# A change to a kernel

A Trainium2 kernel in raw Bass. Each change is traced through the code before it is run; then its result is given, and at the end why.

## The inputs

The reference program's inputs, by name, type and shape:

~~~text
x: float32 [16, 128, 128]
ctx_1024: float32 [16, 128, 128]
L0_xattn_Wq: float32 [16, 128, 64]
L0_xattn_Wk: float32 [16, 128, 64]
L0_xattn_Wv: float32 [16, 128, 64]
L0_xattn_Wo: float32 [1024, 128]
L0_ffn_w_gate: float32 [352, 128]
L0_ffn_w_up: float32 [352, 128]
L0_ffn_w_down: float32 [128, 352]
L1_xattn_Wq: float32 [128, 1024]
L1_xattn_Wk: float32 [128, 1024]
L1_xattn_Wv: float32 [128, 1024]
L1_xattn_Wk_ip: float32 [128, 1024]
L1_xattn_Wv_ip: float32 [128, 1024]
L1_xattn_Wo: float32 [1024, 128]
L1_xattn_bo: float32 [128]
L1_ffn_rw1: float32 [128, 512]
L1_ffn_rb1: float32 [512]
L1_ffn_rw2: float32 [512, 8]
L1_ffn_rb2: float32 [8]
L1_ffn_w1: float32 [8, 128, 512]
L1_ffn_b1: float32 [8, 512]
L1_ffn_w2: float32 [8, 512, 128]
L1_ffn_b2: float32 [8, 128]
~~~

## The kernel

This version passes the check below. Parts that the changes do not touch are left out, as marked.

~~~python
import math
from contextlib import ExitStack
import concourse.bass as bass
from concourse import mybir
ALU = mybir.AluOpType
ACT = mybir.ActivationFunctionType
AX_X = mybir.AxisListType.X
F32 = mybir.dt.float32
F32R = mybir.dt.float32r
I32 = mybir.dt.int32
U32 = mybir.dt.uint32
P = 128
B, S, D = 16, 128, 128
H, HD = 16, 64
INNER = H * HD
PAIR = 2
GROUPS = B // PAIR
HB = 4
BLOCKS = H // HB
STEPS = BLOCKS * 2
# ... lines 21 to 24 left out
QB = 16
E, HID, TOPK = 8, 512, 2
KT_HID = HID // P
QUAD = 4
# ... lines 29 to 35 left out
L1_W = {"Wq": 0, "Wk": 1024, "Wv": 2048, "Wk_ip": 3072, "Wv_ip": 4096}
# ... lines 37 to 42 left out
PARTS = [(0, PAIR), (PAIR, PAIR), (QUAD, QUAD), (2 * QUAD, QUAD), (3 * QUAD, QUAD)]
UNITS = [(0, QUAD), (QUAD, QUAD), (2 * QUAD, QUAD), (3 * QUAD, PAIR), (3 * QUAD + PAIR, PAIR)]
# ... lines 45 to 53 left out
def build_program(nc, x, ctx_in, L0_Wq, L0_Wk, L0_Wv, L0_Wo, w_gate, w_up, w_down,
# ... lines 55 to 57 left out
    def sem(name):
        return keep.enter_context(nc.semaphore(name))
# ... lines 60 to 63 left out
    with keep:
        x_sb = sbuf("x_sb", [P, B, D])
# ... lines 66 to 81 left out
        Wo = [sbuf("Wo0", [P, INNER // P, D], F32, mem), None]
# ... lines 83 to 91 left out
        Wo[1] = sbuf("Wo1", [P, INNER // P, D])
        bo2 = sbuf("bo2", [1, PAIR, D])
        big_raw = sbuf("big_raw", [P, L1_COLS])
# ... lines 95 to 104 left out
        rstd = sbuf("rstd", [P, B], F32, mem)
        stats = sbuf("stats", [P, B, 6], F32, mem)
        mean_var = sbuf("mean_var", [P, B, 2], F32, mem)
        setup_gap = sbuf("setup_gap", [P, 4096 - 3680 - 9 * B], F32, mem)
        xn_sb = [sbuf(f"xn_sb{i}", [P, QUAD, D], F32, mem) for i in range(2)]
# ... lines 110 to 126 left out
        NQ = PAIR * FF
        q_xn = sbuf("q_xn", [P, NQ], F32, mem)
        q_c = sbuf("q_c", [P, NQ], F32, mem)
        q_scale = [sbuf(f"q_scale{i}", [P, 3, NQ // QB], F32, mem) for i in range(2)]
# ... lines 131 to 197 left out
        pf = psum_banks(["pf0", "pf1"], mem)
# ... lines 199 to 207 left out
        py = psum_banks(["py0", "py1"], mem)
        px = psum_banks(["px0", "px1"], mem)
        mem.close()
        s_x = [sem(f"x_loaded{p}") for p in range(len(PARTS))]
        s_ctx = [sem(f"ctx_loaded{p}") for p in range(len(PARTS))]
        s_w0 = [sem(f"w0_loaded{j}") for j in range(6)]
        s_big1 = sem("l1_raw_loaded")
        s_small = sem("small_loaded")
        s_wo0 = sem("l0_wo_loaded")
        s_const = sem("constants")
        s_split0_hi = sem("l0_hi_ready")
        s_split0_lo = sem("l0_lo_ready")
        s_ctxp = sem("ctx_transposed")
        s_ctx_hi = sem("ctx_hi_ready")
        s_ctx_lo = sem("ctx_lo_ready")
        s_split1 = sem("l1_split")
        s_fz = sem("ffn_pad_zeroed")
        s_fw = [sem(f"ffn_w_loaded{i}") for i in range(3)]
        s_bigm = sem("moe_raw_loaded")
        s_w2 = sem("w2_loaded")
        s_splitm = sem("moe_split")
        s_out = sem("out_stored")
        s_w1 = sem("w1_loaded")
        s_blank = sem("slots_blank")
        s_slots = sem("slot_rows_cleared")
        s_sent = sem("early_rows_sent")
        s_sent_late = sem("late_rows_sent")
        s_xt = [sem(f"tile_loaded{i}") for i in range(RING)]
        s_ysc = [sem(f"tile_scattered{i}") for i in range(YB)]
        s_y = [sem(f"y_loaded{q}") for q in range(QUADS)]
        class Chain:
            def __init__(self, eng, name):
                self.eng, self.sem, self.n = eng, sem(name), 0
            def mark(self, ins):
                ins.then_inc(self.sem, 1)
                self.n = self.n + 1
            def need(self):
                self.eng.wait_ge(self.sem, self.n)
            def link(self, ins):
                ins.then_inc(self.sem, 1)
                self.n = self.n + 1
                self.eng.wait_ge(self.sem, self.n)
        def wait_pos(eng, s, n):
            if not isinstance(n, int) or n > 0:
                eng.wait_ge(s, n)
        MS = {k: sem(f"m_{k}") for k in
# ... lines 254 to 256 left out
        SS = {k: sem(k) for k in
# ... lines 258 to 263 left out
        NG = 2 * GROUPS
# ... lines 265 to 280 left out
        def d_at(N):
            for d, at in enumerate(D_AT):
                if N in at:
                    return {"s": 4 + at.index(N), "d": d}
            return {"s": None, "d": None}
        def routes(N):
            return [(u, N - at) for u, at in enumerate(ROUTE_FROM) if 0 <= N - at <= 4]
        def ffn_at(N):
            idle = {"s": None, "n": None, "a": None, "c": None}
            if FFN_FROM <= N < FFN_TO:
                u, before = (N - FFN_FROM) * 4 // 5, (N - FFN_FROM - 1) * 4 // 5
                if u == before:
                    return idle
                F = u // STEPS
                return {"s": u % STEPS, "n": F if F < GROUPS else None, "a": F - 1 if 0 <= F - 1 < GROUPS else None,
                        "c": F - 2 if 0 <= F - 2 < GROUPS else None}
            return idle
        def trunk(eng, step):
            def at(G, s):
                N = G * STEPS + s
                step(G, G % GROUPS, s, G // GROUPS, 1 if G > GROUPS else 0, first=G == 0, last=G == NG - 1,
                     nxt=1 if G >= GROUPS - 1 else 0, f=ffn_at(N), fd=d_at(N))
            for N in range(TAIL):
                G = min(N // STEPS, NG - 1)
                at(G, N - G * STEPS)
            return lambda N: at(NG - 1, N - (NG - 1) * STEPS)
        def three_pass(pe, psum, w, w_cols, act_hi, act_lo, start=True, stop=True):
            hi, lo = w
# ... lines 309 to 315 stand in the diff
        def span(p):
# ... lines 317 to 328 stand in the diff
            b0, nb = PARTS[p]
            return t[:, b0 // PAIR:(b0 + nb) // PAIR, :, :].rearrange("p g s b -> p g b s")
        def ctx_psum(p):
            nb = PARTS[p][1]
            return pf[1][:, 0:nb * S].rearrange("p (g b s) -> p g b s", g=nb // PAIR, b=PAIR)
        def xn_psum(p):
            nb = PARTS[p][1]
            return pf[0][:, 0:nb * S].rearrange("p (b s) -> p b s", b=nb)
        def w0_half(j):
            return j % 3, slice(j // 3 * (INNER // 2), (j // 3 + 1) * (INNER // 2))
        def part_transpose(pe, p):
            b0, nb = PARTS[p]
# ... lines 341 to 349 stand in the diff
            pe.wait_ge(NS["xn"], p + 1)
            for b in range(nb):
                ins = nc.tensor.transpose(pf[0][:, b * S:(b + 1) * S], xn_sb[p % 2][:, b, :], ident[:, :])
            ins.then_inc(NS["xnT"], 1)
        def part_high(act, p):
            act.wait_ge(s_ctxp, p + 1)
            nc.scalar.activation(ctx_view(ctxT_hi, p), ctx_psum(p), ACT.Copy).then_inc(s_ctx_hi, 1)
            act.wait_ge(NS["xnT"], p + 1)
            nc.scalar.activation(xnT_hi[:, span(p), :], xn_psum(p), ACT.Copy).then_inc(NS["hi"], 1)
        def w0_high(act, j):
            i, cols = w0_half(j)
            act.wait_ge(s_w0[j], 16)
            nc.scalar.activation(l0_hi[:, i, cols], w_raw[i][:, cols], ACT.Copy).then_inc(s_split0_hi, 1)
        def setup_tensor(pe):
            pe.wait_ge(s_const, 2)
            part_transpose(pe, 0)
# ... lines 366 to 372 stand in the diff
            dve.wait_ge(s_x[p], 16)
            for b in range(b0, b0 + nb):
                ins = nc.vector.bn_stats(stats[:, b, :], x_sb[:, b, :])
            ins.then_inc(norm_chain, 1)
            dve.wait_ge(norm_chain, 2 * p + 1)
            for b in range(b0, b0 + nb):
                ins = nc.vector.bn_aggr(mean_var[:, b, :], stats[:, b, :])
            ins.then_inc(norm_chain, 1)
            dve.wait_ge(norm_chain, 2 * p + 2)
            nc.vector.tensor_scalar(rstd[:, span(p)], mean_var[:, span(p), 1], EPS, None,
                                    ALU.add).then_inc(NS["stats"], 1)
# ... lines 384 to 390 stand in the diff
            ins.then_inc(NS["xn"], 1)
        def part_low(dve, p):
            dve.wait_ge(s_ctx_hi, p + 1)
            nc.vector.tensor_tensor(ctx_view(ctxT_lo, p), ctx_psum(p), ctx_view(ctxT_hi, p).bitcast(F32),
                                    ALU.subtract).then_inc(s_ctx_lo, 1)
            dve.wait_ge(NS["hi"], p + 1)
            nc.vector.tensor_tensor(xnT_lo[:, span(p), :], xn_psum(p), xnT_hi[:, span(p), :].bitcast(F32),
                                    ALU.subtract).then_inc(NS["lo"], 1)
        def w0_low(dve, j):
            i, cols = w0_half(j)
            dve.wait_ge(s_split0_hi, j + 1)
            nc.vector.tensor_tensor(l0_lo[:, i, cols], w_raw[i][:, cols], l0_hi[:, i, cols].bitcast(F32),
                                    ALU.subtract).then_inc(s_split0_lo, 1)
        def setup_vector(dve):
            statistics(dve, 0)
# ... lines 406 to 443 stand in the diff
        def trunk_tensor(pe):
            def project_q(m, g, hb, lay):
                wait_pos(pe, SS["k_copied"], m)
                if lay == 0:
                    pe.wait_ge(NS["lo"], part_of(g) + 1)
# ... lines 449 to 456 left out
            def project_k(m, g, hb, lay):
                wait_pos(pe, SS["v_copied"], m - 1)
                if lay == 0:
                    pe.wait_ge(s_ctx_lo, part_of(g) + 1)
# ... lines 461 to 469 left out
            def project_v(m, G, hb, lay, last):
                if hb == 0:
                    pe.wait_ge(SS["ctx_staged"], G + 1)
# ... lines 473 to 486 left out
            def slot(s, n, a, c):
# ... lines 488 to 496 left out
                if s == 0 and a is not None:
                    pe.wait_ge(SS["xq"], a + 1)
                    if isinstance(a, int) and a == 0:
                        pe.wait_ge(NS["lo"], len(PARTS))
                        pe.wait_ge(s_ctx_lo, len(PARTS))
                        pe.wait_ge(SS["w_lo"], 2)
                        pe.wait_ge(SS["w_hi"], 3)
# ... lines 504 to 507 left out
                if s == 3 and c is not None:
# ... lines 509 to 513 left out
                    ins.then_inc(SS["down"], 1)
                if s in (4, 6) and a is not None:
                    i = s // 2 - 2
                    if i == 0:
                        pe.wait_ge(SS["loA"], a + 1)
                        wait_pos(pe, SS["x_ffn"], a)
# ... lines 520 to 540 left out
            def router_up(u, k):
                b0, nb = UNITS[u]
# ... lines 543 to 546 left out
                pe.wait_ge(SS["loD"], (b0 + nb) // PAIR)
# ... lines 548 to 555 left out
                three_pass(pe, bank[:, 0:nb * S], (rw_hi, rw_lo), slice(k * P, (k + 1) * P),
                           xnT_hi[:, b0:b0 + nb, :], xnT_lo[:, b0:b0 + nb, :]).then_inc(MS["rh"], 1)
# ... lines 558 to 618 left out
            def step(G, g, s, lay, prev, first=False, last=False, nxt=None, f=None, fd=None):
# ... lines 620 to 623 left out
                if s < STEPS:
# ... lines 625 to 629 left out
                    if par == 0:
# ... lines 631 to 633 left out
                        else:
                            wait_pos(pe, SS["shifted"], g * STEPS + s)
# ... lines 636 to 647 left out
                if s < STEPS:
                    if par == 1:
                        project_v(m, G, hb, lay, last and hb == BLOCKS - 1)
                    elif hb + 1 < BLOCKS:
                        project_q(m + 1, g, hb + 1, lay)
                        project_k(m + 1, g, hb + 1, lay)
                    elif not last:
                        if nxt != lay:
                            pe.wait_ge(s_split1, 2 * GROUPS)
                        if nxt == 1:
# ... lines 658 to 668 stand in the diff
                    route_mid(u, t)
                if (s >= 2 or not first) and s - 2 < STEPS:
                    pe.wait_ge(SS["probs_ready"], n - 1)
                    wait_pos(pe, SS["pT_copied"], n - 2)
# ... lines 673 to 681 left out
                if s % 2 == 0 and (s >= 4 or not first) and s < STEPS + 4:
                    mr = G * BLOCKS + (s - 4) // 2
# ... lines 684 to 696 left out
                if s % 2 == 1 and (s >= 5 or not first) and s < STEPS + 4:
# ... lines 698 to 701 left out
                    if first and s == 5:
                        pe.wait_ge(s_wo0, 16)
# ... lines 704 to 728 left out
        def trunk_scalar(act):
# ... lines 730 to 739 left out
            def mean_square(g, which, src, name):
                act.wait_ge(SS["center" + name], g + 1)
                wait_pos(act, SS["rstd" + name], 2 * g - 1)
# ... lines 743 to 746 left out
            def high(g, bank, name):
                act.wait_ge(SS["t" + name], g + 1)
                nc.scalar.activation(xnT_hi[:, bass.ds(g * PAIR, PAIR), :],
                                     bank[:, 0:PAIR * S].rearrange("p (b s) -> p b s", b=PAIR),
                                     ACT.Copy).then_inc(SS["hi" + name], 1)
# ... lines 752 to 756 left out
            def slot(s, n, a, c):
# ... lines 758 to 762 left out
                if s == 2 and c is not None:
                    for b in range(PAIR):
                        act.wait_ge(SS["hT"], PAIR * c + b + 1)
                        if b == 0:
                            wait_pos(act, SS["down"], c)
# ... lines 768 to 810 left out
            def step(G, g, s, lay, prev, first=False, last=False, nxt=None, f=None, fd=None):
                n = G * STEPS + s
                if s < STEPS:
                    hb, par = s // 2, s % 2
                    m = G * BLOCKS + hb
# ... lines 816 to 820 left out
                if s < STEPS:
# ... lines 822 to 830 left out
                        for j in range(HB):
                            ins = nc.scalar.activation(scores[s % 4][:, j, :], scores[s % 4][:, j, :], ACT.Exp,
                                                       bias=neg_max[:, s % 4, 0, j:j + 1])
                    else:
# ... lines 835 to 845 stand in the diff
                if (s >= 2 or not first) and s - 2 < STEPS:
                    act.wait_ge(SS["pT_ready"], n - 1)
                    wait_pos(act, SS["heads_ready"], G * BLOCKS + (s - 6) // 2 + 1)
                    nc.scalar.activation(probsT[(s - 2) % 4][:, :, :].rearrange("p h s -> p (h s)"),
                                         ps_pT[:, :], ACT.Copy).then_inc(SS["pT_copied"], 1)
                if s % 2 == 0 and (s >= 4 or not first) and s < STEPS + 4:
                    mr = G * BLOCKS + (s - 4) // 2
# ... lines 853 to 860 left out
                for u, t in routes(n):
                    route_end(u, t)
                if s == STEPS - 1 and last:
# ... lines 864 to 869 stand in the diff
            def update_x(mr, g):
                dve.wait_ge(SS["out_ready"], mr + 1)
                wait_pos(dve, SS["x_updated"], mr)
                xs = x_sb[:, bass.ds(g * PAIR, PAIR), :]
                nc.vector.tensor_tensor(xs, ps_heads[:, 0:PAIR * D].rearrange("p (b d) -> p b d", b=PAIR), xs,
                                        ALU.add).then_inc(SS["x_updated"], 1)
            def over_keys(v, width):
                return v.rearrange("p (h a) -> p h a", a=1).broadcast_to([P, HB, width])
            def bc_d(v):
                return v.rearrange("p (b a) -> p b a", a=1).broadcast_to([P, PAIR, D])
            def bc_q(v):
                return v.rearrange("p (n a) -> p n a", a=1).broadcast_to([P, v.shape[-1], QB])
            def blocks(t, n):
                return t[:, 0:n].rearrange("p (n q) -> p n q", q=QB)
            def q_max(qs, src, n):
                chain.mark(nc.vector.tensor_reduce(qs[:, 2, 0:n // QB], src, AX_X, ALU.max,
                                                   apply_absolute_value=True))
            def q_inverse(qs, n):
                sc, inv, amax = (qs[:, i, 0:n // QB] for i in range(3))
                chain.need()
                chain.mark(nc.vector.tensor_scalar(sc, amax, 1.0 / 6.0, 1e-12, ALU.mult, ALU.max))
                chain.need()
                chain.mark(nc.vector.tensor_scalar(amax, sc, 1.0 + 2.0 ** -23, None, ALU.mult))
                chain.need()
                chain.mark(nc.vector.reciprocal(inv, amax))
            def q_divide(qs, dst, src):
                chain.need()
                chain.mark(nc.vector.tensor_tensor(dst, src, bc_q(qs[:, 1, 0:src.shape[1]]), ALU.mult))
            def q_exponent(xn, n):
                chain.need()
                chain.mark(nc.vector.tensor_scalar(q_c[:, 0:n].bitcast(I32), xn[:, 0:n].bitcast(I32), EXPONENT,
                                                   None, ALU.bitwise_and))
            def q_magic(n):
                chain.need()
                chain.mark(nc.vector.tensor_scalar(q_c[:, 0:n], q_c[:, 0:n], 1.0, MAGIC, ALU.max, ALU.mult))
            def q_round(xn, n):
                chain.need()
                chain.mark(nc.vector.tensor_tensor(xn[:, 0:n], xn[:, 0:n], q_c[:, 0:n], ALU.add))
            def q_back(xn, n):
                chain.need()
                chain.mark(nc.vector.tensor_tensor(xn[:, 0:n], xn[:, 0:n], q_c[:, 0:n], ALU.subtract))
            def q_scaled(qs, dst, src):
                chain.need()
                return nc.vector.tensor_tensor(dst, src, bc_q(qs[:, 0, 0:src.shape[1]]), ALU.mult)
            def quantise_weights(part):
                i, stage = divmod(part, 7)
                if stage == 0:
                    dve.wait_ge(s_fw[i], 16 * (1 if i == 2 else 2))
                if stage == 2 and i > 0:
# ... lines 919 to 925 stand in the diff
                    q_inverse(qs, n)
                if stage == 2:
                    q_divide(qs, v, v)
                if stage == 3:
                    q_exponent(src, n)
                    q_magic(n)
                if stage == 4:
                    q_round(src, n)
                if stage == 5:
                    q_back(src, n)
                if stage == 6:
                    q_scaled(qs, v, v).then_inc(SS["w_quant"], 1)
            def row_sums(which, xs):
                chain.mark(nc.vector.tensor_reduce(fmean[:, which, :], xs, AX_X, ALU.add))
            def center(which, dst, xs, name):
                chain.need()
                nc.vector.scalar_tensor_tensor(out=dst[:, :, :], in0=bc_d(fmean[:, which, :]), scalar=-1.0 / D,
                                               in1=xs, op0=ALU.mult, op1=ALU.add).then_inc(SS["center" + name], 1)
            def scale_rows(g, which, dst, name):
                dve.wait_ge(SS["rstd" + name], 2 * g + 2)
                return nc.vector.tensor_tensor(dst[:, :, :], dst[:, :, :], bc_d(frstd[:, which, :]), ALU.mult)
            def low(g, bank, name):
                dve.wait_ge(SS["hi" + name], g + 1)
                nc.vector.tensor_tensor(xnT_lo[:, bass.ds(g * PAIR, PAIR), :],
                                        bank[:, 0:PAIR * S].rearrange("p (b s) -> p b s", b=PAIR),
                                        xnT_hi[:, bass.ds(g * PAIR, PAIR), :].bitcast(F32),
                                        ALU.subtract).then_inc(SS["lo" + name], 1)
            def x_of(g):
                return x_sb[:, bass.ds(g * PAIR, PAIR), :]
            NX, NH = PAIR * D, PAIR * FF
# ... lines 956 to 961 stand in the diff
                    if at == (1, 2):
                        row_sums(0, x_of(n))
                    if at == (1, 3):
                        if a is not None:
                            dve.wait_ge(SS["tA"], a + 1)
                        center(0, fx, x_of(n), "A")
                    if at == (3, 0):
                        chain.mark(scale_rows(n, 0, fx, "A"))
                    if at == (3, 1):
# ... lines 971 to 989 stand in the diff
                    if at == (0, 2):
                        q_magic(NH)
                    if at == (0, 3):
# ... lines 993 to 995 left out
                    if at == (1, 2):
                        q_scaled(q_scale[1], hv, blocks(q_xn, NH)).then_inc(SS["hq"], 1)
                if a is not None and at == (0, 3):
                    dve.wait_ge(SS["hiA"], a + 1)
                    nc.vector.tensor_tensor(fqT_lo[:, :, :],
# ... lines 1001 to 1010 stand in the diff
                        row_sums(1, x_of(c))
                        center(1, fy, x_of(c), "C")
                    if at == (4, 3):
                        scale_rows(c, 1, fy, "C").then_inc(SS["xnC"], 1)
                    if at == (5, 3):
                        low(c, pf[1], "C")
                if d is not None:
                    if at == (4, 3):
                        dve.wait_ge(SS["x_updated"], (GROUPS + d + 1) * BLOCKS)
                    if at == (5, 1):
                        row_sums(2, x_of(d))
                    if at == (5, 2):
                        center(2, fz, x_of(d), "D")
                    if at == (6, 2):
                        dve.wait_ge(SS["rstdD"], 2 * d + 2)
                        nc.vector.tensor_tensor(xs[0][:, d * PAIR:(d + 1) * PAIR, 0:D], fz[:, :, :],
                                                bc_d(frstd[:, 2, :]), ALU.mult).then_inc(SS["xnD"], 1)
                    if at == (7, 3):
                        low(d, pf[0] if d == GROUPS - 1 else ps_pT, "D")
                if a is not None:
# ... lines 1031 to 1053 left out
            def masked_scores(n, s):
                dve.wait_ge(SS["scores_ready"], n + 1)
                wait_pos(dve, SS["probs_ready"], n - 3)
                nc.vector.tensor_tensor(scores[s % 4][:, :, :], bank_of(s % 2),
                                        causal[:, :].rearrange("p (a s) -> p a s", a=1).broadcast_to([P, HB, S]),
                                        ALU.add).then_inc(SS["masked"], 1)
            def row_max(s, src, lay):
                for i, (k0, k1) in enumerate(SEGS[lay]):
                    ins = nc.vector.tensor_reduce(neg_max[:, s % 4, i, :], src[:, :, k0:k1], AX_X, ALU.max,
                                                  negate=True)
                ins.then_inc(SS["max_ready"], 1)
            def exp_sums(n, p4, lay):
                dve.wait_ge(SS["exp_ready"], n)
                for i, (k0, k1) in enumerate(SEGS[lay]):
                    ins = nc.vector.tensor_reduce(sums[:, p4, i, :], scores[p4][:, :, k0:k1], AX_X, ALU.add)
# ... lines 1069 to 1073 left out
            def shifted_scores(n, s):
                wait_pos(dve, SS["probs_ready"], n - 3)
                dve.wait_ge(SS["max_ready"], n + 1)
                for i, (k0, k1) in enumerate(SEGS[1]):
                    ins = nc.vector.tensor_tensor(scores[s % 4][:, :, k0:k1], bank_of(s % 2)[:, :, k0:k1],
                                                  over_keys(neg_max[:, s % 4, i, :], k1 - k0), ALU.add)
                ins.then_inc(SS["shifted"], 1)
# ... lines 1081 to 1100 stand in the diff
                p4, before = (s - 1) % 4, prev if s == 0 else lay
                has_sums = (s >= 1 or not first) and s - 1 < STEPS
                if has_sums and s % 2 == 0:
                    exp_sums(n, p4, before)
                if s % 2 == 0 and (s >= 6 or not first) and s < STEPS + 5:
                    if s >= 6:
                        update_x(G * BLOCKS + (s - 6) // 2, g)
                    else:
                        update_x(G * BLOCKS + (s - 6) // 2, GROUPS - 1 if prev != lay else g - 1)
                if s < STEPS and s % 2 == 0:
# ... lines 1111 to 1153 left out
            def router_product(q, k):
                dve.wait_ge(MS["r_tanh"], q * KT_HID + k + 1)
                nc.vector.scalar_tensor_tensor(out=hidT[k][:, :, :], in0=r_tanh[k % 2][:, :, :], scalar=1.0,
                                               in1=hidT[k][:, :, :], op0=ALU.add, op1=ALU.mult).then_inc(MS["r_silu"], 1)
            def choose(u):
                b0, nb = UNITS[u]
# ... lines 1160 to 1182 left out
                nc.vector.tensor_tensor(chosen[:, 0:nb, :], pick[:, 0:nb, 0, :], pick[:, 0:nb, 1, :],
                                        ALU.add).then_inc(MS["chosen"], 1)
                dve.wait_ge(MS["chosen"], u + 1)
                by_e = chosen[:, 0:nb, :].rearrange("p b e -> p e b")
                if u > 0:
                    chain.link(nc.vector.tensor_reduce(tiles_e[:, :], by_e, AX_X, ALU.add))
                    dve.wait_ge(MS["counted"], u)
                    nc.vector.tensor_tensor(counts[:, u, :], counts[:, u - 1, :], tiles_e[:, :],
                                            ALU.add).then_inc(MS["counted"], 1)
                else:
                    nc.vector.tensor_reduce(counts[:, 0, :], by_e, AX_X, ALU.add).then_inc(MS["counted"], 1)
            def place(u):
                b0, nb = UNITS[u]
# ... lines 1196 to 1217 left out
            def finish_list(i0, n, cum, step_e, first_of):
# ... lines 1219 to 1223 left out
                nc.vector.scalar_tensor_tensor(out=tile_row[:, at], in0=tile_f[:, 0, at], scalar=float(REGION),
                                               in1=tile_f[:, 2, at], op0=ALU.mult, op1=ALU.add).then_inc(MS["list"], 1)
# ... lines 1226 to 1257 left out
        def trunk_gpsimd(pool):
            def stage(G, g, lay):
                if lay == 0:
                    pool.wait_ge(s_ctx_lo, part_of(g) + 1)
# ... lines 1262 to 1266 left out
            def rstd_of(g, which, name):
                pool.wait_ge(SS["ms" + name], g + 1)
                nc.gpsimd.tensor_tensor(frstd[:, which, :], fms[:, which, :], eps_sb[:, :],
                                        ALU.add).then_inc(SS["rstd" + name], 1)
                pool.wait_ge(SS["rstd" + name], 2 * g + 1)
                nc.gpsimd.tensor_tensor(frstd[:, which, :], frstd[:, which, :], minus_half[:, 0:PAIR],
                                        ALU.pow).then_inc(SS["rstd" + name], 1)
            def slot(s, n, a, c):
                if s == 2 and n is not None:
                    rstd_of(n, 0, "A")
                if s == 4 and c is not None:
                    rstd_of(c, 1, "C")
            def step(G, g, s, lay, prev, first=False, last=False, nxt=None, f=None, fd=None):
                n = G * STEPS + s
                nxt = lay if nxt is None else nxt
# ... lines 1282 to 1284 left out
                if (s >= 1 or not first) and s - 1 < STEPS:
# ... lines 1286 to 1288 left out
                    for i, (k0, k1) in enumerate(SEGS[prev if s == 0 else lay]):
                        ins = nc.gpsimd.tensor_tensor(probs[(s - 1) % 2][:, :, k0:k1], scores[r][:, :, k0:k1],
                                                      rsums[:, r, i, :].rearrange("p (h a) -> p h a", a=1)
                                                      .broadcast_to([P, HB, k1 - k0]), ALU.mult)
                    ins.then_inc(SS["probs_ready"], 1)
                if fd["s"] == 6 and n >= ROUTE_FROM[0]:
                    rstd_of(fd["d"], 2, "D")
                if lay == 0:
                    hi, lo, loaded, n_loads, split, per = l1_hi, l1_lo, s_big1, 5, s_split1, L1_COLS // GROUPS
# ... lines 1298 to 1303 stand in the diff
                        pool.wait_ge(loaded, 16 * n_loads)
                        if lay == 1:
                            pool.wait_ge(SS["x_updated"], GROUPS * BLOCKS)
                    cols = bass.ds(g * per, per)
                    nc.gpsimd.tensor_copy(hi[:, cols], big_raw[:, cols]).then_inc(split, 1)
                if splits and s == s_low:
                    cols = bass.ds(g * per, per)
# ... lines 1311 to 1319 stand in the diff
                if n in TWIN_AT:
                    twin(TWIN_AT.index(n))
                for u in range(EARLY_U):
                    if n in SEND_AT[u]:
                        for i in SEND_AT[u][n]:
                            send(u, i // TOPK, i % TOPK)
                if s == STEPS - 1 and not last:
                    pool.wait_ge(SS["v_ready"], (G + 1) * BLOCKS)
# ... lines 1328 to 1331 left out
                    stage(G + 1, 0 if nxt != lay else g + 1, nxt)
# ... lines 1333 to 1335 left out
            def blank(t):
                if t == STEPS - 1:
                    nc.gpsimd.memset(xs[1][:, :, :], 0.0).then_inc(s_blank, 1)
                if t >= STEPS and t % 2 == 0 and (t - STEPS) // 2 <= E:
                    e = (t - STEPS) // 2
# ... lines 1341 to 1364 left out
            def twin(u):
                b0, nb = UNITS[u]
                pool.wait_ge(SS["xnD"], (b0 + nb) // PAIR)
                nc.gpsimd.tensor_copy(xs[1][:, b0:b0 + nb, 0:D], xs[0][:, b0:b0 + nb, 0:D]).then_inc(MS["twins"], 1)
# ... lines 1369 to 1375 left out
                    xs[j][:, b, :], None).then_inc(s_sent if u < EARLY_U else s_sent_late, 16)
            TWIN_AT = (110, 113, 119, 127)
            SEND_AT = [{118: range(0, 3), 119: range(3, 6), 120: range(6, 8)},
# ... lines 1379 to 1384 stand in the diff
            nb = E * KT_HID + KT_HID
            pe.wait_ge(s_small, 16 * 7)
            nc.tensor.transpose(ps_pT[:, 0:nb], bias_rows[:, :], ident[0:nb, 0:nb]).then_inc(MS["bias"], 1)
# ... lines 1388 to 1395 left out
        def moe_tensor(pe, pieces):
            tail, turn_d, router_up, router_logits, ranks = pieces
            U = len(UNITS) - 1
            def piece(i):
                if i == 1:
                    pe.wait_ge(SS["xnD"], GROUPS)
                    turn_d(GROUPS - 1, pf[0])
# ... lines 1403 to 1420 left out
            def up(i):
                pe.wait_ge(MS["xT"], i + 1)
                pe.wait_ge(MS["w1s"], i + 1)
                if i == 0:
                    pe.wait_ge(SS["shifted"], GROUPS * STEPS)
# ... lines 1426 to 1432 left out
            def down(i):
# ... lines 1434 to 1507 left out
        def moe_vector(dve, pieces):
# ... lines 1509 to 1511 left out
            def gate_difference():
                nc.vector.tensor_tensor(gate_p[:, 0, :], top_val[:, :, 1], top_val[:, :, 0],
                                        ALU.subtract).then_inc(MS["dif"], 1)
            def gate_values():
# ... lines 1516 to 1518 left out
                nc.vector.tensor_tensor(gate_p[:, 3, :], gate_p[:, 1, :], gate_p[:, 2, :],
                                        ALU.mult).then_inc(MS["gates"], 1)
# ... lines 1521 to 1529 left out
            def y_out(i):
# ... lines 1531 to 1533 left out
                nc.vector.tensor_tensor(ysb[i % YB][:, :], py[i % 2][:, 0:D], w2s[i % 3][:, 0, KT_HID * D:W2_COLS],
                                        ALU.add).then_inc(MS["y_out"], 1)
# ... lines 1536 to 1580 left out
            for q in range(QUADS):
                dve.wait_ge(s_y[q], 16)
                for j in range(TOPK):
                    for b in range(q * QUAD, (q + 1) * QUAD):
                        ins = nc.vector.scalar_tensor_tensor(out=x_sb[:, b, :], in0=ysum[:, b, j, :],
                                                             scalar=gate_p[:, 2 + j, b:b + 1], in1=x_sb[:, b, :],
                                                             op0=ALU.mult, op1=ALU.add)
# ... lines 1588 to 1590 left out
        def store(sp, q):
            sp.wait_ge(MS["x_final"], q + 1)
            sp.dma_start(out.rearrange("b s d -> s b d")[:, bass.ds(q * QUAD, QUAD), :],
                         x_sb[:, bass.ds(q * QUAD, QUAD), :]).then_inc(s_out, 16)
        block = keep.enter_context(nc.Block())
        @block.sync
        def _(sp):
            def load_x(p):
                sp.dma_start(x_sb[:, span(p), :], x[span(p), :, :].rearrange("b s d -> s b d")).then_inc(s_x[p], 16)
            def load_ctx(p):
                sp.dma_start(ctx_sb[:, span(p), :],
                             ctx_in[span(p), :, :].rearrange("b s d -> s b d")).then_inc(s_ctx[p], 16)
            def load_w0(j):
                i, cols = w0_half(j)
                heads = slice(j // 3 * (H // 2), (j // 3 + 1) * (H // 2))
                sp.dma_start(w_raw[i][:, cols].rearrange("d (h e) -> d h e", h=H // 2),
                             (L0_Wq, L0_Wk, L0_Wv)[i][heads, :, :].rearrange("h d e -> d h e")).then_inc(s_w0[j], 16)
            load_x(0)
            load_w0(0)
# ... lines 1610 to 1620 stand in the diff
            for i, w in enumerate((w_gate, w_up)):
                sp.dma_start(fw_raw[:, i, 0:2, :],
# ... lines 1623 to 1634 stand in the diff
            for bb in range(PAIR):
                sp.dma_start(bo2[:, bb, :], L1_bo.rearrange("(a n) -> a n", a=1)).then_inc(s_small, 16)
            sp.dma_start(rw2_sb[:, :, :], rw2.rearrange("(k p) e -> p k e", p=P)).then_inc(s_small, 16)
            sp.dma_start(rb2_bc[:, :], rb2.rearrange("(a e) -> a e", a=1).broadcast_to([P, E])).then_inc(s_small, 16)
            sp.wait_ge(s_split1, 2 * GROUPS)
            sp.dma_start(big_raw[:, 0:HID], rw1).then_inc(s_bigm, 16)
# ... lines 1641 to 1653 left out
            sp.dma_start(w2b[:, :, KT_HID * D:W2_COLS],
                         b2.rearrange("(a e) n -> a e n", a=1).broadcast_to([P, E, D])).then_inc(s_w2, 16)
# ... lines 1656 to 1732 left out
~~~

## The check

Each version is built for the chip and then run in the instruction-level simulator with its race detector on. The run must end, and the outputs must be finite and agree with the reference within bounds. A version can fail by a data race, a semaphore race, a deadlock, NaN or inf, wrong values, a read of memory that it has not written, or a refusal by the build. The simulator fills memory that was never written with NaN and refuses most reads of bytes that still belong to an earlier tile.

## Change 1, to the kernel above

~~~diff
--- before.py
+++ after.py
@@ -309,7 +309,7 @@
             nc.tensor.matmul(psum, lo[:, w_cols], act_hi, start=start, stop=False)
             nc.tensor.matmul(psum, hi[:, w_cols], act_lo, start=False, stop=False)
             return nc.tensor.matmul(psum, hi[:, w_cols], act_hi, start=False, stop=stop)
-        NS = {k: sem(f"norm0_{k}") for k in ("stats", "rstd", "xn", "xnT", "hi", "lo")}
+        NS = {k: sem(f"norm0_{k}") for k in ("stats", "rstd", "centred", "xn", "xnT", "hi", "lo")}
         norm_chain = sem("norm0_chain")
         def quad(q):
             return slice(q * QUAD, (q + 1) * QUAD)
@@ -317,12 +317,11 @@
             return slice(PARTS[p][0], PARTS[p][0] + PARTS[p][1])
         def part_of(g):
             return next(p for p, (b0, nb) in enumerate(PARTS) if b0 <= g * PAIR < b0 + nb)
-        PART_AT = {1: 0, 2: 3, 3: 17, 4: 20}
-        def part_at(N):
-            for p, at in PART_AT.items():
-                if 0 <= N - at < 3:
-                    return p, N - at
-            return None, None
+        PART_AT = {1: -2, 2: 1, 3: 7, 4: 11}
+        QUANT_FROM, QUANT_TO = 7, 22
+        WT_AT, WT_LOW = (16, 18, 22), (17, 19)
+        def parts_at(N):
+            return [(p, N - at) for p, at in PART_AT.items() if 0 <= N - at < 5]
         def split_of(i, hb):
             return 3 * (hb // 2) + i + 1
         def ctx_view(t, p):
@@ -341,9 +340,6 @@
             pe.wait_ge(s_ctx[p], 16)
             wait_pos(pe, NS["lo"], p)
             wait_pos(pe, s_ctx_lo, p)
-            if p == 3:
-                pe.wait_ge(SS["w_hi"], 3)
-                pe.wait_ge(SS["w_lo"], 2)
             for b in range(nb):
                 ins = nc.tensor.transpose(pf[1][:, b * S:(b + 1) * S], ctx_sb[:, b0 + b, :], ident[:, :])
             ins.then_inc(s_ctxp, 1)
@@ -366,7 +362,7 @@
         def setup_scalar(act):
             w0_high(act, 0)
             part_high(act, 0)
-            for j in range(1, 6):
+            for j in (1, 2):
                 w0_high(act, j)
         def statistics(dve, p):
             b0, nb = PARTS[p]
@@ -384,7 +380,6 @@
         def normalise(dve, p):
             b0, nb = PARTS[p]
             dve.wait_ge(NS["rstd"], p + 1)
-            wait_pos(dve, NS["xnT"], p - 1)
             for b in range(b0, b0 + nb):
                 ins = nc.vector.tensor_scalar(xn_sb[p % 2][:, b - b0, :], x_sb[:, b, :], mean_var[:, b, 0:1],
                                               rstd[:, b:b + 1], ALU.subtract, ALU.mult)
@@ -406,38 +401,53 @@
             normalise(dve, 0)
             w0_low(dve, 0)
             part_low(dve, 0)
-            for j in range(1, 5):
+            for j in (1, 2):
                 w0_low(dve, j)
+            statistics(dve, 1)
+        def over_width(v, nb):
+            return v.rearrange("p (b a) -> p b a", a=1).broadcast_to([P, nb, D])
+        def center_part(pool, p):
+            b0, nb = PARTS[p]
+            wait_pos(pool, NS["xnT"], p - 1)
+            nc.gpsimd.tensor_tensor(xn_sb[p % 2][:, 0:nb, :], x_sb[:, span(p), :],
+                                    over_width(mean_var[:, span(p), 0], nb), ALU.subtract).then_inc(NS["centred"], 1)
+        def scale_part(pool, p):
+            b0, nb = PARTS[p]
+            pool.wait_ge(NS["rstd"], p + 1)
+            pool.wait_ge(NS["centred"], p)
+            nc.gpsimd.tensor_tensor(xn_sb[p % 2][:, 0:nb, :], xn_sb[p % 2][:, 0:nb, :],
+                                    over_width(rstd[:, span(p)], nb), ALU.mult).then_inc(NS["xn"], 1)
         def rstd_part(pool, p):
             pool.wait_ge(NS["stats"], p + 1)
             nc.gpsimd.tensor_tensor(rstd[:, span(p)], rstd[:, span(p)], minus_half[:, span(p)],
                                     ALU.pow).then_inc(NS["rstd"], 1)
-        def weights_transpose(pe, s):
-            if s in (2, 4):
-                i = s // 2 - 1
+        def weights_transpose(pe, N):
+            if N in WT_AT[:2]:
+                i = WT_AT.index(N)
                 pe.wait_ge(SS["w_quant"], i + 1)
+                pe.wait_ge(s_ctx_lo if i else NS["lo"], len(PARTS))
                 for t, (r0, rn) in enumerate(FT):
                     ins = nc.tensor.transpose(pf[i][:, r0:r0 + rn], fw_raw[0:rn, i, t, :], ident[0:rn, 0:rn])
                 ins.then_inc(SS["wT_ready"], 1)
-            if s == 7:
+            if N == WT_AT[2]:
                 pe.wait_ge(SS["w_quant"], 3)
                 pe.wait_ge(SS["w_lo"], 1)
                 for t, (r0, rn) in enumerate(FT):
                     ins = nc.tensor.transpose(pf[0][0:rn, t * P:(t + 1) * P], dw_raw[:, r0:r0 + rn], ident[:, :])
                 ins.then_inc(SS["wT_ready"], 1)
-        def weights_high(act, s):
-            if s in (2, 4):
-                i = s // 2 - 1
+        def weights_high(act, N):
+            if N in WT_AT[:2]:
+                i = WT_AT.index(N)
                 act.wait_ge(SS["wT_ready"], i + 1)
                 nc.scalar.activation(guT_hi[:, i, :], pf[i][:, 0:FF], ACT.Copy).then_inc(SS["w_hi"], 1)
-            if s == 7:
+            if N == WT_AT[2]:
                 act.wait_ge(SS["wT_ready"], 3)
                 for t, (r0, rn) in enumerate(FT):
                     ins = nc.scalar.activation(dnT[0:rn, t, :], pf[0][0:rn, t * P:(t + 1) * P], ACT.Copy)
                 ins.then_inc(SS["w_hi"], 1)
-        def weights_low(dve, s):
-            if s in (3, 5):
-                i = s // 2 - 1
+        def weights_low(dve, N):
+            if N in WT_LOW:
+                i = WT_LOW.index(N)
                 dve.wait_ge(SS["w_hi"], i + 1)
                 nc.vector.tensor_tensor(guT_lo[:, i, :], pf[i][:, 0:FF], guT_hi[:, i, :].bitcast(F32),
                                         ALU.subtract).then_inc(SS["w_lo"], 1)
@@ -658,11 +668,10 @@
                             pe.wait_ge(SS["loC"], 1 if nxt != lay else g + 2)
                         project_q(m + 1, 0 if nxt != lay else g + 1, 0, nxt)
                         project_k(m + 1, 0 if nxt != lay else g + 1, 0, nxt)
-                if G == 1:
-                    weights_transpose(pe, s)
-                p, t = part_at(n)
-                if t == 1:
-                    part_transpose(pe, p)
+                weights_transpose(pe, n)
+                for p, t in parts_at(n):
+                    if t == 3:
+                        part_transpose(pe, p)
                 if f["s"] in (0, 3, 5, 6, 7):
                     slot(**f)
                 for u, t in routes(n):
@@ -835,11 +844,10 @@
                         act.wait_ge(SS["shifted"], g * STEPS + s + 1)
                         ins = nc.scalar.activation(scores[s % 4][:, :, :], scores[s % 4][:, :, :], ACT.Exp)
                     ins.then_inc(SS["exp_ready"], 1)
-                if G == 1:
-                    weights_high(act, s)
-                p, t = part_at(n)
-                if t == 1:
-                    part_high(act, p)
+                weights_high(act, n)
+                for p, t in parts_at(n):
+                    if t == 3:
+                        part_high(act, p)
                 slot(**f)
                 for u, t in routes(n):
                     route_mid(u, t)
@@ -864,6 +872,8 @@
                     nc.scalar.preload_act_table(ACT.Silu)
             copy_q(0, 0)
             copy_k(0, 0)
+            for j in (3, 4, 5):
+                w0_high(act, j)
             return trunk(act, step), mean_square, high, router_silu
         def trunk_vector(dve):
             chain = Chain(dve, "t_chain")
@@ -919,7 +929,7 @@
                     dve.wait_ge(SS["w_quant"], i)
                 n = FF if i == 2 else len(FT) * P
                 src = dw_raw[:, :] if i == 2 else fw_raw[:, i, :, :].rearrange("p t n -> p (t n)")
-                v, qs = src.rearrange("p (n q) -> p n q", q=QB), q_scale[i % 2]
+                v, qs = src.rearrange("p (n q) -> p n q", q=QB), q_scale[min(i, 1)]
                 if stage == 0:
                     q_max(qs, v, n)
                 if stage == 1:
@@ -956,6 +966,11 @@
             fx_flat = fx[:, :, :].rearrange("p b d -> p (b d)")
             fxv = fx[:, :, :].rearrange("p b (n q) -> p (b n) q", q=QB)
             hv = silu_h[:, :, :].rearrange("p b (n q) -> p (b n) q", q=QB)
+            def x_plus(c):
+                if c is not None:
+                    dve.wait_ge(SS["down"], c + 1)
+                    nc.vector.tensor_tensor(x_of(c), pf[1][:, 0:PAIR * D].rearrange("p (b d) -> p b d", b=PAIR),
+                                            x_of(c), ALU.add).then_inc(SS["x_ffn"], 1)
             def slot(s, part, n=None, a=None, c=None, d=None):
                 at = (s, part)
                 if n is not None:
@@ -971,19 +986,22 @@
                         chain.need()
                         q_max(q_scale[0], fxv, NX)
                     if at == (3, 2):
+                        x_plus(c)
                         q_inverse(q_scale[0], NX)
                     if at == (3, 3):
                         q_divide(q_scale[0], fxv, fxv)
-                    if at == (4, 0):
+                    if at == (5, 0):
                         q_exponent(fx_flat, NX)
-                    if at == (4, 2):
+                    if at == (5, 1):
                         q_magic(NX)
-                    if at == (4, 3):
+                    if at == (5, 3):
                         q_round(fx_flat, NX)
-                    if at == (5, 0):
+                    if at == (6, 0):
                         q_back(fx_flat, NX)
-                    if at == (5, 3):
+                    if at == (6, 1):
                         q_scaled(q_scale[0], fxv, fxv).then_inc(SS["xq"], 1)
+                elif at == (3, 2):
+                    x_plus(c)
                 if c is not None:
                     if at == (0, 1):
                         q_exponent(q_xn, NH)
@@ -1001,10 +1019,6 @@
                                             pf[0][:, 0:PAIR * S].rearrange("p (b s) -> p b s", b=PAIR),
                                             fqT_hi[:, :, :].bitcast(F32), ALU.subtract).then_inc(SS["loA"], 1)
                 if c is not None:
-                    if at == (3, 2):
-                        dve.wait_ge(SS["down"], c + 1)
-                        nc.vector.tensor_tensor(x_of(c), pf[1][:, 0:PAIR * D].rearrange("p (b d) -> p b d", b=PAIR),
-                                                x_of(c), ALU.add).then_inc(SS["x_ffn"], 1)
                     if at == (3, 3):
                         dve.wait_ge(SS["x_ffn"], c + 1)
                     if at == (4, 0):
@@ -1081,20 +1095,20 @@
             def step(G, g, s, lay, prev, first=False, last=False, nxt=None, f=None, fd=None):
                 n = G * STEPS + s
                 def part(i):
-                    if n == STEPS - 1 and i > 0:
-                        quantise_weights(i - 1)
-                    if G == 1 and i > 0 and 2 + 3 * s + i < 21:
-                        quantise_weights(2 + 3 * s + i)
-                    if G == 1 and i == 0:
-                        weights_low(dve, s)
-                    p, t = part_at(n)
-                    if t == 0 and i == 1:
-                        statistics(dve, p)
-                    if t == 0 and i == 3:
-                        normalise(dve, p)
-                    if t == 2 and i == 0:
-                        part_low(dve, p)
-                    if n == 0 and i == 2:
+                    if i == 0:
+                        weights_low(dve, n)
+                    if i in (2, 3) and QUANT_FROM <= n < QUANT_TO:
+                        now = [k for k in range(21) if QUANT_FROM + k * (QUANT_TO - QUANT_FROM) // 21 == n]
+                        if i - 2 < len(now):
+                            quantise_weights(now[i - 2])
+                    for p, t in parts_at(n):
+                        if t == 0 and i == 3:
+                            statistics(dve, p)
+                        if t == 4 and i == 0:
+                            part_low(dve, p)
+                    if n == 0 and i in (2, 3):
+                        w0_low(dve, i + 1)
+                    if n == 1 and i == 2:
                         w0_low(dve, 5)
                     slot(part=i, **f)
                     slot(part=i, **fd)
@@ -1298,6 +1312,8 @@
                 else:
                     hi, lo, loaded, n_loads, split, per = rw_hi, rw_lo, s_bigm, 1, s_splitm, HID // RW_GROUPS
                 s_copy, s_low = ((1, 3), (5, 6))[lay]
+                if G == 0:
+                    s_copy, s_low = 5, 6
                 splits = lay == 0 or g < RW_GROUPS
                 if splits and s == s_copy:
                     if g == 0:
@@ -1311,9 +1327,12 @@
                     pool.wait_ge(split, 2 * g + 1)
                     nc.gpsimd.tensor_tensor(lo[:, cols], big_raw[:, cols], hi[:, cols].bitcast(F32),
                                             ALU.subtract).then_inc(split, 1)
-                p, t = part_at(n)
-                if t == 0:
-                    rstd_part(pool, p)
+                for p, t in parts_at(n):
+                    if t == 1:
+                        rstd_part(pool, p)
+                        center_part(pool, p)
+                    if t == 2:
+                        scale_part(pool, p)
                 blank(n - GROUPS * STEPS)
                 if n >= ROUTE_FROM[0]:
                     dispatch_constants(n - ROUTE_FROM[0])
@@ -1379,6 +1398,8 @@
                        {121: range(0, 3), 122: range(3, 6), 123: range(6, 8)},
                        {124: range(0, 2), 125: range(2, 4), 126: range(4, 6), 128: range(6, 8)}]
             stage(0, 0, 0)
+            rstd_part(pool, 1)
+            center_part(pool, 1)
             return trunk(pool, step), rstd_of, twin, send
         RH = slice(0, HID)
         def bias_transpose(pe):
@@ -1610,11 +1631,10 @@
             load_ctx(0)
             load_w0(1)
             load_w0(2)
-            load_w0(3)
-            load_w0(4)
             load_x(1)
             load_ctx(1)
-            load_w0(5)
+            for j in (3, 4, 5):
+                load_w0(j)
             load_x(2)
             load_ctx(2)
             sp.wait_ge(s_fz, 1)
@@ -1623,12 +1643,12 @@
                              w[0:2 * P, :].rearrange("(t p) n -> p t n", p=P)).then_inc(s_fw[i], 16)
                 sp.dma_start(fw_raw[0:FT[2][1], i, 2, :], w[2 * P:FF, :]).then_inc(s_fw[i], 16)
             sp.dma_start(dw_raw[:, :], w_down).then_inc(s_fw[2], 16)
+            sp.dma_start(Wo[0][:, :, :], L0_Wo.rearrange("(t p) n -> p t n", p=P)).then_inc(s_wo0, 16)
+            for name, w in (("Wq", L1_Wq), ("Wk", L1_Wk), ("Wv", L1_Wv), ("Wk_ip", L1_Wk_ip), ("Wv_ip", L1_Wv_ip)):
+                sp.dma_start(big_raw[:, L1_W[name]:L1_W[name] + INNER], w).then_inc(s_big1, 16)
             for p in (3, 4):
                 load_x(p)
                 load_ctx(p)
-            sp.dma_start(Wo[0][:, :, :], L0_Wo.rearrange("(t p) n -> p t n", p=P)).then_inc(s_wo0, 16)
-            for name, w in (("Wq", L1_Wq), ("Wk", L1_Wk), ("Wv", L1_Wv), ("Wk_ip", L1_Wk_ip), ("Wv_ip", L1_Wv_ip)):
-                sp.dma_start(big_raw[:, L1_W[name]:L1_W[name] + INNER], w).then_inc(s_big1, 16)
             sp.dma_start(Wo[1][:, :, :], L1_Wo.rearrange("(t p) n -> p t n", p=P)).then_inc(s_small, 16)
             sp.dma_start(bias_rows[0:E * KT_HID, :], b1.rearrange("e (k p) -> (e k) p", p=P)).then_inc(s_small, 16)
             sp.dma_start(bias_rows[E * KT_HID:, :], rb1.rearrange("(k p) -> k p", p=P)).then_inc(s_small, 16)
~~~

### Trace

1. Hunks in order.
- `NS` gains `centred`.
- `PART_AT` becomes `{1: -2, 2: 1, 3: 7, 4: 11}` with five stages. `QUANT_FROM`, `QUANT_TO`, `WT_AT` and `WT_LOW` appear.
- `part_transpose` loses its `p == 3` waits on `w_hi` and `w_lo`.
- Setup keeps weight halves 0 to 2 and adds `statistics(dve, 1)`; `normalise` loses a wait.
- New Pool work `center_part` and `scale_part` on `xn_sb`, `mean_var` and `rstd`.
- Weight transposes (banks `pf[0]`, `pf[1]`) go by step N, with waits on `NS["lo"]` or `s_ctx_lo`.
- Halves 3 to 5 of `w0_high` follow `copy_k(0, 0)`.
- `q_scale[i % 2]` becomes `q_scale[min(i, 1)]`.
- `x_plus` now precedes `q_inverse`; the FFN rounding moves to slots 5 and 6.
- The Vector `part` schedule is rewritten. The Pool split for G=0 moves to s=5 and 6. SP loads are reordered.

2. Stage table. Part 1: N=0 is t=2, N=1 is t=3, N=2 is t=4; its t=0 and t=1 work sits in setup and after `stage(0, 0, 0)`. Part 2 runs 1..5, part 3 runs 7..11, part 4 runs 11..15. Every part gets statistics, rstd, transpose, high and low exactly once, and parts 1 to 4 center and scale exactly once, in ascending p. The counts `2 * p + 1`, `p + 1` and `centred >= p` therefore hold: part 0 never increments `centred`, so part 1 makes it 1 and part 4 makes it 4.

3. Does `center_part` read `mean_var` before it is written? It has no wait on `stats` itself. `rstd_part(pool, p)` stands just before it both times and does `pool.wait_ge(NS["stats"], p + 1)`; that increment comes from a Vector instruction behind `norm_chain >= 2 * p + 2`. The same route covers `x_sb`, since `statistics` waits `s_x[p]`.

4. Does `scale_part` read its own engine's fresh output unsafely? The Trainium skill's GPSIMD page says consecutive Pool instructions are no barrier between cores. Here `NS["rstd"] >= p + 1` and `NS["centred"] >= p` wait on both producers. Operands are SBUF fp32 with a broadcast [P, nb] view, and nothing touches PSUM, so the engine may run it.

5. Overwrite of `xn_sb[p % 2]`. `wait_pos(pool, NS["xnT"], p - 1)`: p=1 waits for nothing, and buffer 1 is unused before it; p=2 waits 1, the transpose of part 0; p=4 waits 3, that of part 2. The wait dropped from `normalise` was for p - 1 = -1 at its only remaining call, so it emitted nothing.

6. Can two engines' increments of `NS["xn"]` satisfy one wait? Vector gives the first, Pool the rest. Pool's `scale_part(1)` needs `rstd >= 2`, hence `stats >= 2`, hence `statistics(dve, 1)`, which sits after `part_low(dve, 0)`. That one waited `hi >= 1`, which came after PE passed `xn >= 1`. The increments are ordered.

7. Weight halves. ACT does j=0, part 0, 1, 2, the two copies, then 3, 4, 5; `s_split0_hi` keeps its order. Vector does `w0_low` 0, 1, 2 in setup, 3 and 4 at n=0 (i=2, 3), 5 at n=1. `split_of(0, 2)` is 4, wanted by PE at n=2; `split_of(1, 2)` is 5, also n=2; `split_of(2, 2)` is 6 for `project_v` at n=5. The copies need only hb 0, meaning counts 1 and 2, both given in setup. No cycle appears. `w_raw` lives slightly longer; its placement and the writer behind `s_fz` are left out.

8. Pipeline waits for a middle part, p=2. Vector n=1 gives stats 3; Pool n=2 centers and n=3 scales, giving xn 3; PE N=4 waits `lo >= 2` (Vector n=2, i=0) and xn 3; ACT N=4 copies; Vector n=5 subtracts. Pool's n=3 probabilities concern n=2 and need nothing from PE N=4. First consumer of part 1 is `project_q` at n=6 with `lo >= 2`, met at n=2. Group 2 is wanted at n=14 with `lo >= 3`, met at n=5. Part 3 is wanted at n=30. Nothing waits forward.

9. PSUM banks. With the `p == 3` waits gone, do weights and parts collide in `pf`? The last part transpose is N=14, the first weight transpose N=16. For i=0 on `pf[0]` the wait is `NS["lo"] >= 5`, whose increment follows ACT's and Vector's reads of `pf[0]`. For i=1 on `pf[1]` it is `s_ctx_lo >= 5`. At N=22 `pf[0]` waits `w_lo >= 1`, after both reads of the gate weights. The first FFN transposes wait `w_hi >= 3` and `w_lo >= 2`. Every reuse is fenced.

10. Quantisation schedule, 7 + k*15//21. k=0,1 at 7; 2 at 8; 3,4 at 9; 5 at 10; 6 at 11; 7,8 at 12; 9 at 13; 10,11 at 14; 12 at 15; 13 at 16; 14,15 at 17; 16 at 18; 17,18 at 19; 19 at 20; 20 at 21. Never more than two, so none is lost. `w_quant` reaches 1 at n=11, 2 at n=16, 3 at n=21, ahead of N=16, 18, 22. `WT_LOW` 17 and 19 follow ACT at 16 and 18.

11. `q_scale[1]` now serves i=1 and i=2 in succession. `q_scaled` of i=1 (k=13) reads `qs[:, 0]` and is not on the chain; k=15 writes it before the `w_quant >= 2` wait of stage 2. Is that an unordered overwrite? k=15 starts with `chain.need()`, waiting for `q_max` of k=14, queued on Vector after k=13. The Trainium skill says the Vector queue is strict FIFO, and `bn_stats` loops signalled by their last member already lean on the same order. The overwrite is ordered.

12. `q_c` is shared by weights and FFN. i=2 holds it from k=17 (n=19, i=2) to k=19 (n=20, i=2). FFN group 0 holds it from (5, 0) to (6, 0), at `FFN_FROM + 7` to `FFN_FROM + 8`. An `FFN_FROM` of 12 or 13 would interleave them and spoil values; 14 or more puts (5, 0) at N=21 or later, after the last use. `FFN_FROM` is left out. PE's `loC` wait for the last group (n=118, against slot u=77, 97 steps in) only bounds it to about 20. The old place (4, 0), five steps in, would have collided for 14, so the move fits 14 without proving it.

13. FFN moves. `xq` rises at (6, 1), still before its reader at the next round's s=0. `x_plus` waits only for `down`, which `q_inverse` never feeds, and the `elif` covers rounds without n. The wait `x_ffn >= c + 1` at (3, 3) follows it. Left-out lines 1031 to 1053 may also use `q_c`; no claim is made on them.

14. Pool split for G=0: copy at s=5 behind `s_big1 >= 80`, low at s=6 behind `split >= 1`; later groups stay at 1 and 3, so counts stay 2g + 1. The reordered SP loads all stand behind waits they had or need none, and each consumer waits its own semaphore.

15. Weighing. No printed line shows a fault. The riskiest new access is the Pool write to `xn_sb`, closed by `wait_pos(pool, NS["xnT"], p - 1)`, with the weight transposes into `pf` closed by `len(PARTS)`. What remains open is the unseen `FFN_FROM` against `q_c`, which would give wrong values, and the unseen overlay of `w_raw`. The forecast is a pass.

Verdict before the run: it passes the check (chance of passing: 81 in 100).

### Result

The version passed the check. It also gave the right result on a Trainium2 chip.

## Why change 1 passed

A near version deadlocked:

~~~text
DeadlockException: Deadlock detected!
simulate(): machine quiescent with 21 timeline(s) still parked — deadlock:
  core 0 I-1923: parked on SemWait { wait: SyncWait { sync_type: semaphore, id: 247, ant_name: Some("norm0_xnT"), wait_mode: sem_ge_imm, wait_value: Some(3), wait_reg: None }, receive_overhead_ns: 8 }
  core 0 I-4253: parked on SemWait { wait: SyncWait { sync_type: semaphore, id: 246, ant_name: Some("norm0_xn"), wait_mode: sem_ge_imm, wait_value: Some(3), wait_reg: None }, receive_overhead_ns: 29 }
[cut]
~~~

From that version to this one (the hunks that bear on the fault; 2 others are left out):

~~~diff
--- before.py
+++ after.py
@@ -321,9 +321,6 @@
         QUANT_FROM, QUANT_TO = 7, 22
         WT_AT, WT_LOW = (16, 18, 22), (17, 19)
-        def part_at(N):
-            for p, at in PART_AT.items():
-                if 0 <= N - at < 5:
-                    return p, N - at
-            return None, None
+        def parts_at(N):
+            return [(p, N - at) for p, at in PART_AT.items() if 0 <= N - at < 5]
         def split_of(i, hb):
             return 3 * (hb // 2) + i + 1
@@ -1105,9 +1102,9 @@
                         if i - 2 < len(now):
                             quantise_weights(now[i - 2])
-                    p, t = part_at(n)
-                    if t == 0 and i == 3:
-                        statistics(dve, p)
-                    if t == 4 and i == 0:
-                        part_low(dve, p)
+                    for p, t in parts_at(n):
+                        if t == 0 and i == 3:
+                            statistics(dve, p)
+                        if t == 4 and i == 0:
+                            part_low(dve, p)
                     if n == 0 and i in (2, 3):
                         w0_low(dve, i + 1)
@@ -1331,10 +1328,10 @@
                     nc.gpsimd.tensor_tensor(lo[:, cols], big_raw[:, cols], hi[:, cols].bitcast(F32),
                                             ALU.subtract).then_inc(split, 1)
-                p, t = part_at(n)
-                if t == 1:
-                    rstd_part(pool, p)
-                    center_part(pool, p)
-                if t == 2:
-                    scale_part(pool, p)
+                for p, t in parts_at(n):
+                    if t == 1:
+                        rstd_part(pool, p)
+                        center_part(pool, p)
+                    if t == 2:
+                        scale_part(pool, p)
                 blank(n - GROUPS * STEPS)
                 if n >= ROUTE_FROM[0]:
~~~

The schedule could most easily break where the part windows overlap. With `PART_AT = {1: -2, 2: 1, 3: 7, 4: 11}` and five stages, parts 1 and 2 share N=1 and N=2, and parts 3 and 4 share N=11. `parts_at` returns every match, so the stages of both parts are issued: at N=1 PE transposes part 1 while Vector does `statistics(dve, 2)`.

The near version's `part_at` returned only the first match. It lost `statistics(dve, 2)` at N=1, `rstd_part(pool, 2)` and `center_part(pool, 2)` at N=2, and `statistics(dve, 4)` at N=11. `scale_part(pool, 2)` at N=3 then waits for `NS["rstd"]` 3 and `NS["centred"]` 2, while only 2 and 1 are ever given. So `xn` stays at 2.

The message fits: the `norm0_xn` wait for 3 is the one in `part_transpose(pe, 2)`, and the `norm0_xnT` wait for 3 is likely the one in `part_high(act, 2)`. The message names no engine, and Pool's own wait would be in the cut part. The rule comes from the code: each part's stages must all be emitted, since later waits count them. The chip result is reported separately.

The trace in hindsight. Step 2 decided it: it lists every part's stages as issued exactly once, with the counts that follow. It prints the windows -2..2 implicitly, 1..5, 7..11 and 11..15, but does not point out that they share N=1, 2 and 11, nor that the list returned by `parts_at` is what saves the doubled steps. Step 8 follows part 2 through those very steps correctly. Steps 7 and 12 rested partly on left-out lines: the placement of `w_raw` and the value of `FFN_FROM`. Step 13 made no claim on lines 1031 to 1053. The pass settles these for the checker; the right result on the chip agrees but proves no ordering.

To carry over. When stage windows are widened or moved so that two of them cover the same step, check that the lookup returns every match, and count each semaphore's increments per part against the waits that follow.
